# Attention/MoE pipeline of a fused layer: moving early projection, transpose and router results to a different PSUM bank, reordering each engine's steady loop, and regrouping the input loads

A Trainium2 kernel in raw Bass, reviewed for correctness before it was run.

## The reference

~~~python
import numpy as np
import jax
import jax.numpy as jnp
def _softmax(x, axis=-1):
    return jax.nn.softmax(x, axis=axis)
def _gelu(x):
    return jax.nn.gelu(x, approximate=True)
def _silu(x):
    return jax.nn.silu(x)
def _sigmoid(x):
    return jax.nn.sigmoid(x)
def _layernorm(x, axis=-1, eps=1e-05):
    m = jnp.mean(x, axis=axis, keepdims=True)
    v = jnp.var(x, axis=axis, keepdims=True)
    return (x - m) / jnp.sqrt(v + eps)
def _scatter_add(tgt, idx, src, axis=0):
    return tgt.at[idx].add(src)
def _segment_sum(src, seg, n):
    return jax.ops.segment_sum(src, seg, n)
kernel_name = 'mk_sandwich_d1_jaxref_r8_6a6fe5'
def setup_inputs(seed: int=0):
    np.random.seed(seed)
    _w = jnp.asarray
    def _L0_attn_setup():
        import jax, jax.numpy as jnp
        import numpy as np
        import math
        H = 16
        SEG = 128
        DIL = 2
        def hilbert_perm(M: int) -> jnp.ndarray:
            g = int(math.ceil(math.sqrt(M)))
            grid = np.arange(g * g).reshape(g, g)
            grid[1::2] = grid[1::2, ::-1]
            flat = grid.reshape(-1)
            flat = flat[flat < M][:M]
            return jnp.asarray(flat, dtype=jnp.int32)
        key = jax.random.key(seed)
        kx, kq, ko = jax.random.split(key, 3)
        B, M, D = (4, 512, 128)
        x = jax.random.normal(kx, (B, M, D), dtype=jnp.float32)
        w_qkv = jax.random.normal(kq, (3 * D, D), dtype=jnp.float32) * D ** (-0.5)
        w_out = jax.random.normal(ko, (D, D), dtype=jnp.float32) * D ** (-0.5)
        return {'x': x, 'w_qkv': w_qkv, 'w_out': w_out}
    _L0_attn_in = _L0_attn_setup()
    def _L0_ffn_setup():
        import jax, jax.numpy as jnp
        import numpy as np
        D = 128
        F = 128
        E = 8
        K = 2
        B, T = (2, 256)
        def _moe_forward(x, router_w, w1, w2, shared_gate_up, shared_down, shared_gate_w):
            b, t, d = x.shape
            xf = x.reshape(-1, d)
            n = xf.shape[0]
            logits = xf @ router_w
            probs = jax.nn.softmax(logits, axis=-1)
            topw, topi = jax.lax.top_k(probs, K)
            combine = jnp.zeros((n, E), dtype=probs.dtype).at[jnp.arange(n)[:, None], topi].add(topw)
            h = jax.nn.silu(jnp.einsum('nd,edf->nef', xf, w1))
            ye = jnp.einsum('nef,efd->ned', h, w2)
            routed = jnp.einsum('ne,ned->nd', combine, ye)
            gu = xf @ shared_gate_up
            gate, up = (gu[:, :F], gu[:, F:])
            shared = jax.nn.silu(gate) * up @ shared_down
            shared = jax.nn.sigmoid(xf @ shared_gate_w) * shared
            return (routed + shared).reshape(b, t, d)
        key = jax.random.key(seed)
        ks = jax.random.split(key, 7)
        std = 0.02
        x = jax.random.normal(ks[0], (B, T, D), dtype=jnp.float32)
        router_w = jax.random.normal(ks[1], (D, E), dtype=jnp.float32) * std
        w1 = jax.random.normal(ks[2], (E, D, F), dtype=jnp.float32) * std
        w2 = jax.random.normal(ks[3], (E, F, D), dtype=jnp.float32) * std
        shared_gate_up = jax.random.normal(ks[4], (D, 2 * F), dtype=jnp.float32) * std
        shared_down = jax.random.normal(ks[5], (F, D), dtype=jnp.float32) * std
        shared_gate_w = jax.random.normal(ks[6], (D, 1), dtype=jnp.float32) * std
        return {'x': x, 'router_w': router_w, 'w1': w1, 'w2': w2, 'shared_gate_up': shared_gate_up, 'shared_down': shared_down, 'shared_gate_w': shared_gate_w}
    _L0_ffn_in = _L0_ffn_setup()
    _d = {'L0_attn_x': _L0_attn_in['x'], 'L0_attn_w_qkv': _L0_attn_in['w_qkv'], 'L0_attn_w_out': _L0_attn_in['w_out'], 'L0_ffn_router_w': _L0_ffn_in['router_w'], 'L0_ffn_w1': _L0_ffn_in['w1'], 'L0_ffn_w2': _L0_ffn_in['w2'], 'L0_ffn_shared_gate_up': _L0_ffn_in['shared_gate_up'], 'L0_ffn_shared_down': _L0_ffn_in['shared_down'], 'L0_ffn_shared_gate_w': _L0_ffn_in['shared_gate_w']}
    _x0 = _d['L0_attn_x']
    _d['L0_attn_x'] = jax.random.normal(jax.random.fold_in(jax.random.key(seed), 1), (4, 512, 128), dtype=_x0.dtype)
    del _x0
    return _d
def reference(L0_attn_x, L0_attn_w_qkv, L0_attn_w_out, L0_ffn_router_w, L0_ffn_w1, L0_ffn_w2, L0_ffn_shared_gate_up, L0_ffn_shared_down, L0_ffn_shared_gate_w):
    def _L0_attn_ref(x, w_qkv, w_out):
        import jax, jax.numpy as jnp
        import numpy as np
        import math
        H = 16
        SEG = 128
        DIL = 2
        def hilbert_perm(M: int) -> jnp.ndarray:
            g = int(math.ceil(math.sqrt(M)))
            grid = np.arange(g * g).reshape(g, g)
            grid[1::2] = grid[1::2, ::-1]
            flat = grid.reshape(-1)
            flat = flat[flat < M][:M]
            return jnp.asarray(flat, dtype=jnp.int32)
        B, M, Dm = x.shape
        hd = Dm // H
        scale = hd ** (-0.5)
        S = M // SEG
        qkv = x @ w_qkv.T
        qkv = qkv.reshape(B, M, 3, H, hd)
        q = qkv[:, :, 0].transpose(0, 2, 1, 3)
        k = qkv[:, :, 1].transpose(0, 2, 1, 3)
        v = qkv[:, :, 2].transpose(0, 2, 1, 3)
        perm = hilbert_perm(M)
        qh = q[:, :, perm]
        kh = k[:, :, perm]
        vh = v[:, :, perm]
        qh = qh.reshape(B, H, S, SEG, hd)
        kd = kh.reshape(B, H, S, SEG, hd)[:, :, :, ::DIL]
        vd = vh.reshape(B, H, S, SEG, hd)[:, :, :, ::DIL]
        scores = jnp.einsum('bhsqd,bhskd->bhsqk', qh * scale, kd)
        attn = jax.nn.softmax(scores, axis=-1)
        o = jnp.einsum('bhsqk,bhskd->bhsqd', attn, vd)
        o = o.reshape(B, H, M, hd).transpose(0, 2, 1, 3).reshape(B, M, Dm)
        return o @ w_out.T
    def _L0_ffn_ref(x, router_w, w1, w2, shared_gate_up, shared_down, shared_gate_w):
        import jax, jax.numpy as jnp
        import numpy as np
        D = 128
        F = 128
        E = 8
        K = 2
        B, T = (2, 256)
        def _moe_forward(x, router_w, w1, w2, shared_gate_up, shared_down, shared_gate_w):
            b, t, d = x.shape
            xf = x.reshape(-1, d)
            n = xf.shape[0]
            logits = xf @ router_w
            probs = jax.nn.softmax(logits, axis=-1)
            topw, topi = jax.lax.top_k(probs, K)
            combine = jnp.zeros((n, E), dtype=probs.dtype).at[jnp.arange(n)[:, None], topi].add(topw)
            h = jax.nn.silu(jnp.einsum('nd,edf->nef', xf, w1))
            ye = jnp.einsum('nef,efd->ned', h, w2)
            routed = jnp.einsum('ne,ned->nd', combine, ye)
            gu = xf @ shared_gate_up
            gate, up = (gu[:, :F], gu[:, F:])
            shared = jax.nn.silu(gate) * up @ shared_down
            shared = jax.nn.sigmoid(xf @ shared_gate_w) * shared
            return (routed + shared).reshape(b, t, d)
        return _moe_forward(x, router_w, w1, w2, shared_gate_up, shared_down, shared_gate_w)
    x = L0_attn_x
    x = x + _layernorm(_L0_attn_ref(_layernorm(x, axis=-1), L0_attn_w_qkv, L0_attn_w_out), axis=-1)
    x = x + _layernorm(_L0_ffn_ref(_layernorm(x, axis=-1), L0_ffn_router_w, L0_ffn_w1, L0_ffn_w2, L0_ffn_shared_gate_up, L0_ffn_shared_down, L0_ffn_shared_gate_w), axis=-1)
    return x
_drawn_inputs = setup_inputs
def setup_inputs(seed=0):
    import zlib
    import numpy as np
    out = dict(_drawn_inputs(seed))
    spreads = {}
    factors = {}
    for name, (base, spread) in spreads.items():
        noise = np.random.default_rng([zlib.crc32(name.encode()), seed]).standard_normal(out[name].shape)
        drawn = base * np.exp(spread * noise) if base else spread * noise
        out[name] = jnp.asarray(drawn.astype(out[name].dtype))
    for name, factor in factors.items():
        out[name] = (out[name] * factor).astype(out[name].dtype)
    return out
~~~

## The kernel before

This version passed the check below.

Parts that the change does not touch are left out, as marked.

~~~python
import math
from contextlib import ExitStack
import concourse.bass as bass
from concourse import mybir
F32 = mybir.dt.float32
F32R = mybir.dt.float32r
U32 = mybir.dt.uint32
ACT = mybir.ActivationFunctionType
ALU = mybir.AluOpType
AX = mybir.AxisListType
P = 128
B, T, D = 4, 512, 128
NT = T // P
H, HD = 16, 8
G = 4
HG = H // G
KEYS = 64
KB = NT * KEYS
SNAKE = 23
E = 8
RC = E + 2
VW = 32
QSCALE = float(HD) ** -0.5
EPS = 1e-5
MROW = 96
C_ID, C_SEL = 0, P
C_HM = C_SEL + G * 8 * 32
C_ONE = C_HM + HG
C_VM = C_ONE + G * HG
C_VB = C_VM + 2
C_IO = C_VB + VW
C_END = C_IO + E
# ... lines 33 to 48 left out
def program(nc, x, w_qkv, w_out, router_w, w1, w2, gate_up, down, gate_w, consts, out):
    rows, tail = snake_parts()
    with ExitStack() as ctx:
        def sb(name, shape, dt=F32):
            return ctx.enter_context(nc.sbuf_tensor(name, shape, dt))
        def sem(name):
            return ctx.enter_context(nc.semaphore(name))
        cst = sb("cst", [P, C_END])
        sel = sb("sel", [P, G, 8, 32], F32R)
        X = sb("X", [P, B, NT, D])
        XN = sb("XN", [P, 2, NT, D])
# ... lines 60 to 82 left out
        Y = sb("Y", [P, NT, D])
        O = sb("O", [P, 2, NT, D])
        oT = sb("oT", [P, T])
        TR = sb("TR", [P, B, NT, D])
        X3 = sb("X3", [P, NT, D])
        XH = sb("XH", [P, B, T], F32R)
        XL = sb("XL", [P, B, T], F32R)
# ... lines 90 to 105 left out
        FO = XN
        LG = sb("LG", [P, B, NT, RC])
        DL = sb("DL", [P, B, NT, E + 1])
        EX = sb("EX", [P, B, NT, E + 1])
        EZ = sb("EZ", [P, B, NT])
        PB = sb("PB", [P, B, NT, E])
        M8 = sb("M8", [P, B, NT, 8])
        I8 = sb("I8", [P, B, NT, 8], U32)
        EQ = sb("EQ", [P, B, 2, NT, E])
        CW = sb("CW", [P, B, NT, E])
        nmx = sb("nmx", [P, B, 3, NT])
        SG = sb("SG", [P, B, NT])
        mh = sb("mh", [P, B, NT])
        ST = sb("ST", [P, 4, B, NT, 6])
        MV = sb("MV", [P, 4, B, NT, 2])
        VE = sb("VE", [P, 4, B, NT])
        RS = sb("RS", [P, 4, B, NT])
        NM = sb("NM", [P, 4, B, NT])
# ... lines 124 to 126 left out
        ps = [ctx.enter_context(nc.psum_tensor(f"bank{i}", [P, 512], F32)) for i in range(8)]
        S1, S2 = ps[0:2], ps[2:4]
        PA, PBk = ps[4], ps[5]
        PC, PD = ps[6], ps[7]
        names = ("ld_cst ld_wqkv ld_wout ld_w1 ld_w2 ld_gu ld_dwn ld_rw "
                 "selr kones vones mzero nhalf_set base_set wT woT_ps wTh wTl woTr "
                 "w1hs w1ls guhs guls rwhs rwls rwz "
                 "xn xT_ps xh xl qc xk qh ql kc kh kl v_ps vb qs_ps qs ks_ps ks kb_d kb_p "
                 "s1 mx mq mT_ps mev s2 ex pv avc at rd on oT_ps oTs y tr x3n x3T_ps x3h x3l rt lg "
                 "nx dl ez sm rs8 pb m8 i8 eq eqs cw z1 sg "
                 "yc h th_s sh0 sh hp ys ya yb pa fa f1 f2 mh_s step").split()
        S = {n: sem(n) for n in names}
        ld_x = [sem(f"ld_x{b}") for b in range(B)]
        st, ag, ve, pw, nm = ([sem(f"{n}{k}") for k in range(4)] for n in ("st", "ag", "ve", "pw", "nm"))
        stored = [sem(f"stored{b}") for b in range(B)]
        ld_id, kdma = sem("ld_id"), sem("kdma")
        ident = cst[:, C_ID:C_ID + P]
        x_v = x.rearrange("b (t p) d -> b p t d", p=P)
        out_v = out.rearrange("b (t p) d -> b p t d", p=P)
        def bank(t, n, w=P):
            return t[:, 0:n * w].rearrange("p (n w) -> p n w", n=n)
        def s2_bank(n):
            return n % 2 if n < 8 * (B - 1) else 0
        def snake(src, dst):
            s = src[:, 0:rows * SNAKE].rearrange("p (r two c) -> p r two c", two=2, c=SNAKE)
            d = dst[:, 0:rows * SNAKE].rearrange("p (r two c) -> p r two c", two=2, c=SNAKE)
            return [(s[:, :, 0], d[:, :, 0]), (s[:, :, 1, ::-1], d[:, :, 1]), (src[:, tail:T], dst[:, tail:T])]
        def wait_weighted(engine, m):
            name, value = weighted(m)
            engine.wait_ge(S[name], value)
        block = ctx.enter_context(nc.Block())
        @block.sync
        def _(sp):
            sp.dma_start(wqkv_n[:], w_qkv.rearrange("(c p) d -> p c d", p=P)).then_inc(S["ld_wqkv"], 16)
            sp.dma_start(cst[:, P:C_END], consts[:, P:C_END]).then_inc(S["ld_cst"], 16)
            for b in range(1, B):
                sp.dma_start(X[:, b], x_v[b]).then_inc(ld_x[b], 16)
            sp.dma_start(w1n[:], w1.rearrange("e d f -> d e f")).then_inc(S["ld_w1"], 16)
            sp.dma_start(w2n[:], w2.rearrange("e f d -> f e d")).then_inc(S["ld_w2"], 16)
            sp.wait_ge(S["kones"], 1)
            for u in range(2):
                for s in range(NT):
                    sp.dma_start(Kb[MROW:P, u, :, s].bitcast(F32), kone[MROW:P].bitcast(F32)).then_inc(kdma, 16)
            for b in range(B):
                sp.wait_ge(S["f2"], NT * (b + 1))
                sp.dma_start(out_v[b], FO[:, b % 2]).then_inc(stored[b], 16)
            for b in range(B):
                sp.wait_ge(stored[b], 16)
        @block.gpsimd
        def _(pool):
            nc.gpsimd.memset(nhalf[:], -0.5).then_inc(S["nhalf_set"], 1)
            nc.gpsimd.memset(base[:, :, 0:E], math.e).then_inc(S["base_set"], 1)
            nc.gpsimd.memset(base[:, :, E:E + 1], 1 / math.e).then_inc(S["base_set"], 1)
            nc.gpsimd.memset(rwn[:, E + 1:RC], 0.0).then_inc(S["rwz"], 1)
            nc.gpsimd.memset(Mq[:].bitcast(F32), 0.0).then_inc(S["mzero"], 1)
            def w_low(lo, full, hi, hs_, n, signal):
                pool.wait_ge(hs_, n)
                nc.gpsimd.tensor_tensor(lo, full, hi.bitcast(F32), ALU.subtract).then_inc(signal, 1)
            def k_blocks(b):
                pool.wait_ge(S["ld_cst"], 16)
# ... lines 187 to 205 left out
            def router_exp(b):
                pool.wait_ge(S["base_set"], 2)
                pool.wait_ge(S["dl"], 2 * (b + 1))
                nc.gpsimd.tensor_tensor(EX[:, b], base[:], DL[:, b], ALU.pow).then_inc(S["ez"], 2)
            def powers(k, b, n=1):
                pool.wait_ge(ve[k], b + n)
                if k == 0 and b == 0:
                    pool.wait_ge(S["nhalf_set"], 1)
                for c in range(b, b + n):
                    nc.gpsimd.tensor_tensor(RS[:, k, c], VE[:, k, c], nhalf[:], ALU.pow).then_inc(pw[k], 1)
            powers(0, 0)
            powers(0, 1)
            key_columns(0)
            k_blocks(0)
            powers(0, 2)
            powers(0, 3)
            key_columns(1)
            k_blocks(1)
            w_low(rwl[:], rwn[:], rwh[:], S["rwhs"], 1, S["rwls"])
            w_low(gul[:], gun[:], guh[:], S["guhs"], 1, S["guls"])
            def add_weighted(b):
                for j in (1, 2):
                    pool.wait_ge(S["yb"], weighted((E + 1) * b + 2 * j + 2)[1])
                    if j == 2:
                        pool.wait_ge(S["pa"], 2 * b + 1)
                    nc.gpsimd.tensor_tensor(Tm[:, 0], Tm[:, 0], Tm[:, j], ALU.add).then_inc(S["pa"], 1)
            for i in range(B):
                if i >= 1:
                    powers(1, i - 1)
                    powers(2, i - 1)
                if i == B - 1:
                    add_weighted(0)
# ... lines 238 to 242 left out
            for b in range(B):
                powers(3, b)
                if b == 0:
                    powers(1, B - 1)
                    powers(2, B - 1)
                    router_exp(B - 2)
                if b == 1:
# ... lines 250 to 253 left out
        def _(pe):
            mm, tp = nc.tensor.matmul, nc.tensor.transpose
            def weights_T():
                pe.wait_ge(ld_id, 16)
                pe.wait_ge(S["ld_wqkv"], 16)
                for c in range(3):
                    i = tp(PC[:, c * P:(c + 1) * P], wqkv_n[:, c], ident)
                i.then_inc(S["wT"], 1)
                pe.wait_ge(S["ld_wout"], 16)
                tp(PD[:, 0:P], wout_n[:], ident).then_inc(S["woT_ps"], 1)
            def x_T(b):
                if b >= 1:
                    pe.wait_ge(S["qs"], G * b - 1)
                for t in range(NT):
                    pe.wait_ge(S["xn"], NT * b + t + 1)
                    i = tp(PA[:, t * P:(t + 1) * P], XN[:, b % 2, t], ident)
                i.then_inc(S["xT_ps"], 1)
            def split3(out_, wh, wl, vh, vl):
                mm(out_, wh, vh, start=True, stop=False)
                mm(out_, wl, vh, start=False, stop=False)
                return mm(out_, wh, vl, start=False, stop=True)
            def qkv(b):
                pe.wait_ge(S["xh"], 3 * (b + 1))
# ... lines 277 to 282 left out
                split3(PBk[:], wqkvh[:, 0], wqkvl[:, 0], xTh[:], xTl[:]).then_inc(S["qc"], 1)
                split3(PA[:, 0:KB], wqkvh[:, 1], wqkvl[:, 1], xTh[:, 0:T:2], xTl[:, 0:T:2]).then_inc(S["kc"], 1)
            def select_k(b):
                if b == 0:
# ... lines 287 to 298 left out
            def select_q(b, g):
                if g < 2:
                    pe.wait_ge(S["ks"], 2 * b + g + 1)
                else:
                    pe.wait_ge(S["qs"], G * b + g - 1)
                o = (PA, PBk)[g % 2][0:MROW, :]
                mm(o, sel[:, g, 0:3], qch[:], start=True, stop=False)
                mm(o, sel[:, g, 2:5], qcl[:], start=False, stop=True).then_inc(S["qs_ps"], 1)
            def values(b):
                pe.wait_ge(S["qs"], G * b + G)
                pe.wait_ge(S["xk"], 2 * b + 2)
                for s in range(NT):
                    o = PBk[:, s * P:(s + 1) * P]
                    mm(o, xkh[:, s], wqkvh[:, 2], start=True, stop=False)
                    mm(o, xkh[:, s], wqkvl[:, 2], start=False, stop=False)
                    i = mm(o, xkl[:, s], wqkvh[:, 2], start=False, stop=True)
                i.then_inc(S["v_ps"], 1)
            def scores_q(b, s):
                for half in range(2):
                    n = (b * NT + s) * 2 + half
                    if half == 0:
                        pe.wait_ge(S["qs"], G * (b + 1))
                        pe.wait_ge(S["kb_d"], HG * (b + 1))
                    else:
                        pe.wait_ge(S["kb_p"], 2 * (b + 1))
                    if n >= 2:
                        pe.wait_ge(S["mx"], n - 1)
                    if s == 1 and b >= 2:
                        if half == 0:
                            pe.wait_ge(S["yc"], b - 1)
                        elif b >= 3:
                            pe.wait_ge(S["lg"], b - 2)
                    for j in range(2):
                        g = 2 * half + j
                        i = mm(S1[n % 2][:, j * 256:(j + 1) * 256], Qs[0:MROW, b % 2, g, s * P:(s + 1) * P],
                               Kb[0:MROW, b % 2, g, s], start=True, stop=True)
                    i.then_inc(S["s1"], 1)
            def max_T(b):
                pe.wait_ge(S["mq"], 2 * (b + 1))
                if b >= 1:
                    pe.wait_ge(S["avc"], NT * b)
                for s in range(NT):
                    i = tp(PC[:, s * P:(s + 1) * P], Mq[:, b % 2, s].bitcast(F32), ident)
                i.then_inc(S["mT_ps"], 1)
            def scores_k(b, s, halves=(0, 1)):
                for half in halves:
                    n = (b * NT + s) * 2 + half
                    pe.wait_ge(S["mev"], 2 * b + half + 1)
                    if b == 0 and s == 0 and half == 0:
                        pe.wait_ge(kdma, 16 * 2 * NT)
                    if n >= 2:
                        pe.wait_ge(S["ex"], n if b == B - 1 else n - 1)
                    for j in range(4):
                        g, pr = 2 * half + j // 2, j % 2
                        i = mm(S2[s2_bank(n)][:, j * P:(j + 1) * P],
                               Kb[:, b % 2, g, s, 2 * pr:2 * pr + 2],
                               Qs[:, b % 2, g, s * P:(s + 1) * P], start=True, stop=True)
                    i.then_inc(S["s2"], 1)
            def attend(b, s):
                if s == 0:
                    pe.wait_ge(S["mev"], 2 * b + 2)
# ... lines 360 to 363 left out
                for half in range(2):
                    n = (b * NT + s) * 2 + half
                    pe.wait_ge(S["ex"], n + 1)
                    for j in range(4):
                        i = mm(PC[j * VW:(j + 1) * VW, (s % 2) * 2 * P + half * P:(s % 2) * 2 * P + (half + 1) * P],
                               Vb[:, b % 2, s, half * 4 + j], Pr[:, n % 4, j], start=True, stop=True)
                i.then_inc(S["pv"], 1)
            def attend_T(b, s):
                pe.wait_ge(S["avc"], NT * b + s + 1)
                if s == 0 and b >= 1:
                    pe.wait_ge(S["oTs"], b)
                if s == 2:
                    pe.wait_ge(S["on"], 2 * b + 1)
                for half in range(2):
                    c = (s % 2) * 2 * P + half * P
                    i = tp(PD[:, c:c + P], AVs[:, s % 2, half * P:(half + 1) * P], ident)
                i.then_inc(S["at"], 1)
            def output_T(b):
                pe.wait_ge(S["on"], 2 * (b + 1))
                for s in range(NT):
                    i = tp(PD[:, s * P:(s + 1) * P], O[:, b % 2, s], ident)
                i.then_inc(S["oT_ps"], 1)
            def project(b):
                pe.wait_ge(S["oTs"], b + 1)
                if b < B - 1:
                    pe.wait_ge(S["mx"], 8 * (b + 2) + (b + 2 < B))
                else:
                    wait_weighted(pe, E - 1)
                for s in range(NT):
                    i = mm(S1[0][:, s * P:(s + 1) * P], oT[:, s * P:(s + 1) * P], woT[:], start=True, stop=True)
                i.then_inc(S["y"], 1)
            def moe_in(b):
                pe.wait_ge(S["x3n"], NT * (b + 1))
                pe.wait_ge(S["mx"], min(8 * (b + 3) + 2, 8 * B))
                for s in range(NT):
                    i = tp(S1[1][:, s * P:(s + 1) * P], X3[:, s], ident)
                i.then_inc(S["x3T_ps"], 1)
            def router(b):
                pe.wait_ge(S["x3h"], b + 1)
                pe.wait_ge(S["x3l"], b + 1)
                pe.wait_ge(S["rwhs"], 1)
                pe.wait_ge(S["rwls"], 1)
                for s in range(NT):
                    xh, xl = XH[:, b, s * P:(s + 1) * P], XL[:, b, s * P:(s + 1) * P]
                    o = S1[1][:, s * RC:(s + 1) * RC]
                    mm(o, xh, rwh[:], start=True, stop=False)
                    mm(o, xh, rwl[:], start=False, stop=False)
                    i = mm(o, xl, rwh[:], start=False, stop=True)
                i.then_inc(S["rt"], 1)
            weights_T()
            x_T(0)
            qkv(0)
            select_k(0)
            for g in range(G):
                select_q(0, g)
            scores_q(0, 0)
            x_T(1)
            values(0)
            scores_q(0, 1)
            qkv(1)
            scores_q(0, 2)
            select_k(1)
            scores_q(0, 3)
            for g in range(G):
                select_q(1, g)
            for i in range(B - 1):
                p1 = i + 2 < B
                max_T(i)
                scores_q(i + 1, 0)
                if i >= 1:
                    output_T(i - 1)
                if i >= 2:
                    moe_in(i - 2)
                scores_k(i, 0)
                values(i + 1)
                if i >= 1:
                    project(i - 1)
                scores_k(i, 1)
                if i >= 2:
                    router(i - 2)
                attend(i, 0)
                scores_q(i + 1, 1)
                if p1:
                    x_T(i + 2)
                scores_k(i, 2)
                attend_T(i, 0)
                attend(i, 1)
                scores_q(i + 1, 2)
                if p1:
                    qkv(i + 2)
                scores_k(i, 3)
                attend_T(i, 1)
                attend(i, 2)
                if p1:
                    select_k(i + 2)
                scores_q(i + 1, 3)
                attend_T(i, 2)
                attend(i, 3)
                if p1:
                    for g in range(G):
                        select_q(i + 2, g)
                attend_T(i, 3)
            def hidden(n, wh, wl, b):
                if b == 0:
                    if n == 0:
                        pe.wait_ge(S["vb"], NT * B)
                        pe.wait_ge(S["qs"], G * B)
                    elif n >= 2:
                        pe.wait_ge(S["sh0"], max(1, n - 2))
                        if n == 3:
                            pe.wait_ge(S["hp"], 1)
                elif n < E + 5:
                    if n == E + 2:
                        pe.wait_ge(S["ex"], 8 * B)
                    elif n == E + 3:
                        pe.wait_ge(S["sh0"], E)
                    else:
                        wait_weighted(pe, E)
                else:
                    m = n - 3
                    pe.wait_ge(S["sh"], sh_count(m))
                    if m % (E + 2) == 1:
                        pe.wait_ge(S["hp"], m // (E + 2) + 1)
                split3(ps[hidden_bank(n)][:], wh, wl, XH[:, b], XL[:, b]).then_inc(S["h"], 1)
            def outputs(n, lhs, w):
                if n < E + 1:
                    if n == 0:
                        pe.wait_ge(S["ex"], 8 * (B - 1))
                    elif n == 1:
                        pe.wait_ge(S["yc"], B - 1)
                    else:
                        wait_weighted(pe, n - 2)
# ... lines 496 to 520 left out
            pe.wait_ge(S["ld_w2"], 16)
            pe.wait_ge(S["ld_dwn"], 16)
            max_T(i)
            gate(0)
# ... lines 525 to 567 left out
            for b in range(1, B):
                if b == 1:
                    project(B - 1)
                expert_h(b, 0)
                shared_o(b)
                for e in range(E):
                    if e + 1 < E:
                        expert_h(b, e + 1)
                    elif b + 1 < B:
                        gate(b + 1)
                        up(b + 1)
                    expert_o(b, e)
                    if b == 1 and e == 5:
                        moe_in(B - 1)
                    if b == 1 and e == 7:
                        router(B - 1)
        @block.scalar
        def _(act):
            A = nc.scalar.activation
            act.dma_start(X[:, 0], x_v[0]).then_inc(ld_x[0], 16)
            act.dma_start(cst[:, 0:P], consts[:, 0:P]).then_inc(ld_id, 16)
            act.dma_start(wout_n[:], w_out).then_inc(S["ld_wout"], 16)
            act.dma_start(gun[:], gate_up.rearrange("d (c f) -> d c f", c=2)).then_inc(S["ld_gu"], 16)
            act.dma_start(dwn[:], down).then_inc(S["ld_dwn"], 16)
            act.dma_start(rwn[:, 0:E], router_w).then_inc(S["ld_rw"], 16)
            act.dma_start(rwn[:, E:E + 1], gate_w).then_inc(S["ld_rw"], 16)
            def normalise_x(b):
                act.wait_ge(nm[0], b + 1)
                act.wait_ge(ld_x[b], 16)
                if b >= 2:
                    act.wait_ge(S["xT_ps"], b - 1)
                for t in range(NT):
                    A(XN[:, b % 2, t], X[:, b, t], ACT.Identity, scale=RS[:, 0, b, t:t + 1],
                      bias=NM[:, 0, b, t:t + 1]).then_inc(S["xn"], 1)
            def x_high(b):
                act.wait_ge(S["xT_ps"], b + 1)
                if b >= 1:
                    act.wait_ge(S["kc"], b)
                    act.wait_ge(S["xk"], 2 * b)
                for s_, d_ in snake(PA, xTh):
                    A(d_, s_, ACT.Copy).then_inc(S["xh"], 1)
            def max_rows(b, half):
                act.wait_ge(S["mT_ps"], b + 1)
                src = PC[MROW:P, 0:T].unsqueeze(1).to_broadcast([P - MROW, 2, T])
                if b >= 2:
                    act.wait_ge(S["s2"], 8 * (b - 1))
                A(Qs[MROW:P, b % 2, 2 * half:2 * half + 2], src, ACT.Copy).then_inc(S["mev"], 1)
            def qk_high(b):
                act.wait_ge(S["qc"], b + 1)
                if b >= 1:
                    act.wait_ge(S["qs_ps"], G * b)
                A(qch[:], PBk[:], ACT.Copy, scale=QSCALE).then_inc(S["qh"], 1)
                act.wait_ge(S["kc"], b + 1)
                if b >= 1:
                    act.wait_ge(S["ks_ps"], 2 * b)
                A(kch[:], PA[:, 0:KB], ACT.Copy).then_inc(S["kh"], 1)
            def o_copy(b):
                act.wait_ge(S["oT_ps"], b + 1)
                if b >= 1:
                    act.wait_ge(S["y"], b)
                A(oT[:], PD[:], ACT.Copy).then_inc(S["oTs"], 1)
            def y_copy(b):
                act.wait_ge(S["y"], b + 1)
                if b >= 1:
                    act.wait_ge(S["tr"], NT * b)
                A(Y[:], bank(S1[0], NT), ACT.Copy).then_inc(S["yc"], 1)
            def q_rows(b, g):
                if b >= 2:
                    act.wait_ge(S["s2"], 8 * (b - 1))
                act.wait_ge(S["qs_ps"], G * b + g + 1)
                A(Qs[0:MROW, b % 2, g], (PA, PBk)[g % 2][0:MROW, :], ACT.Copy).then_inc(S["qs"], 1)
            def k_rows(b, half):
                act.wait_ge(S["ks_ps"], 2 * b + half + 1)
                if b >= 1:
                    act.wait_ge(*((S["kb_d"], HG * b) if half == 0 else (S["kb_p"], 2 * b)))
                A(Ks[0:MROW, 2 * half:2 * half + 2], (PA, PBk)[half][0:MROW, :].rearrange(
                    "p (g n) -> p g n", g=2), ACT.Copy).then_inc(S["ks"], 1)
            def attended(b, s):
                n = NT * b + s
                act.wait_ge(S["pv"], n + 1)
                if n >= 2:
                    act.wait_ge(S["at"], n - 1)
                A(AVs[:, s % 2], PC[:, (s % 2) * 2 * P:(s % 2 + 1) * 2 * P], ACT.Copy).then_inc(S["avc"], 1)
            def exps(b, s, halves=(0, 1)):
                for half in halves:
                    n = (b * NT + s) * 2 + half
                    act.wait_ge(S["s2"], n + 1)
                    if n >= 4:
                        act.wait_ge(S["pv"], (n - 4) // 2 + 1)
                    A(Pr[:, n % 4], bank(S2[s2_bank(n)], 4), ACT.Exp).then_inc(S["ex"], 1)
            def normalise_3(b):
                act.wait_ge(nm[2], b + 1)
                if b >= 1:
                    act.wait_ge(S["x3T_ps"], b)
                for t in range(NT):
                    A(X3[:, t], TR[:, b, t], ACT.Identity, scale=RS[:, 2, b, t:t + 1],
                      bias=NM[:, 2, b, t:t + 1]).then_inc(S["x3n"], 1)
            def x3_high(b):
                act.wait_ge(S["x3T_ps"], b + 1)
                A(XH[:, b], S1[1][:], ACT.Copy).then_inc(S["x3h"], 1)
            def router_exp(b):
                act.wait_ge(S["dl"], 2 * (b + 1))
                A(EX[:, b, :, 0:E], DL[:, b, :, 0:E], ACT.Exp).then_inc(S["ez"], 1)
                A(EX[:, b, :, E:E + 1], DL[:, b, :, E:E + 1], ACT.Exp, scale=-1.0).then_inc(S["ez"], 1)
            act.wait_ge(S["nhalf_set"], 1)
            A(warm[:], nhalf[:, 0:1], ACT.Exp)
            normalise_x(0)
            act.wait_ge(S["wT"], 1)
            A(wqkvh[:], bank(PC, 3), ACT.Copy).then_inc(S["wTh"], 1)
            x_high(0)
            act.wait_ge(S["woT_ps"], 1)
            A(woT[:], PD[:, 0:P], ACT.Copy).then_inc(S["woTr"], 1)
            act.wait_ge(S["ld_cst"], 16)
            A(kone[MROW:P], cst[MROW:P, C_ONE:C_ONE + G * HG].rearrange("p (g h) -> p g h", g=G).unsqueeze(3)
              .to_broadcast([P - MROW, G, HG, KEYS]), ACT.Copy).then_inc(S["kones"], 1)
            qk_high(0)
            k_rows(0, 0)
# ... lines 685 to 688 left out
            x_high(1)
            act.wait_ge(S["ld_rw"], 32)
            act.wait_ge(S["rwz"], 1)
            A(rwh[:], rwn[:], ACT.Copy).then_inc(S["rwhs"], 1)
            act.wait_ge(S["ld_gu"], 16)
            A(guh[:], gun[:], ACT.Copy).then_inc(S["guhs"], 1)
            qk_high(1)
            k_rows(1, 0)
            k_rows(1, 1)
            for g in range(G):
                q_rows(1, g)
            normalise_x(2)
            for i in range(B - 1):
                p1 = i + 2 < B
                max_rows(i, 0)
                max_rows(i, 1)
                if i >= 1:
                    o_copy(i - 1)
                exps(i, 0)
                if i >= 2:
                    x3_high(i - 2)
                if i >= 1:
                    y_copy(i - 1)
                exps(i, 1)
                attended(i, 0)
                if p1:
                    x_high(i + 2)
                exps(i, 2)
                attended(i, 1)
                exps(i, 3)
                if p1:
                    qk_high(i + 2)
                if i >= 1:
                    normalise_3(i - 1)
                attended(i, 2)
                if p1:
                    k_rows(i + 2, 0)
                    k_rows(i + 2, 1)
                attended(i, 3)
                if p1:
                    for g in range(G):
                        q_rows(i + 2, g)
# ... lines 731 to 734 left out
                if i == 0:
                    act.wait_ge(S["ld_w1"], 16)
                    A(w1h[:], w1n[:], ACT.Copy).then_inc(S["w1hs"], 1)
            def tanh(k):
                n, m = (0, 0) if k < 0 else (k + 2, k + 1)
# ... lines 740 to 827 left out
        def _(dve):
            V = nc.vector
# ... lines 830 to 846 left out
            def stats_x(b):
                dve.wait_ge(ld_x[b], 16)
                stats(0, b, [X[:, b, t] for t in range(NT)])
            def x_low(b):
                dve.wait_ge(S["xh"], 3 * (b + 1))
                if b >= 1:
                    dve.wait_ge(S["kc"], b)
                    dve.wait_ge(S["xk"], 2 * b)
                for (s_, d_), (_, h_) in zip(snake(PA, xTl), snake(PA, xTh)):
                    V.tensor_tensor(d_, s_, h_.bitcast(F32), ALU.subtract).then_inc(S["xl"], 1)
            def qk_low(b):
                dve.wait_ge(S["qh"], b + 1)
                V.scalar_tensor_tensor(out=qcl[:], in0=PBk[:], scalar=QSCALE, in1=qch[:].bitcast(F32),
                                       op0=ALU.mult, op1=ALU.subtract).then_inc(S["ql"], 1)
                dve.wait_ge(S["kh"], b + 1)
                V.tensor_tensor(kcl[:], PA[:, 0:KB], kch[:].bitcast(F32), ALU.subtract).then_inc(S["kl"], 1)
            def v_blocks(b):
                dve.wait_ge(S["v_ps"], b + 1)
                if b >= 2:
# ... lines 866 to 871 left out
            def k_blocks(b):
# ... lines 873 to 875 left out
                for h in range(HG):
                    V.tensor_scalar(Kb[0:MROW, b % 2, 0:2, :, h].rearrange("p g s k -> p (g s) k"),
                                    Ks[0:MROW, 0:2].bitcast(F32).rearrange("p g (s k) -> p (g s) k", k=KEYS),
                                    cst[0:MROW, C_HM + h:C_HM + h + 1], None, ALU.mult).then_inc(S["kb_d"], 1)
            def maxima(b, s):
                for half in range(2):
                    n = (b * NT + s) * 2 + half
                    dve.wait_ge(S["s1"], n + 1)
                    V.tensor_reduce(negm[:, b % 2, s, 8 * half:8 * half + 8], bank(S1[n % 2], 8, KEYS), AX.X,
                                    ALU.max, negate=True).then_inc(S["mx"], 1)
            def max_split(b):
                dve.wait_ge(S["mx"], 8 * (b + 1))
                if b == 0:
                    dve.wait_ge(S["mzero"], 1)
                V.tensor_copy(Mq[:, b % 2, :, MROW:MROW + H], negm[:, b % 2]).then_inc(S["mq"], 1)
                dve.wait_ge(S["mq"], 2 * b + 1)
                V.tensor_tensor(Mq[:, b % 2, :, MROW + H:P], negm[:, b % 2],
                                Mq[:, b % 2, :, MROW:MROW + H].bitcast(F32), ALU.subtract).then_inc(S["mq"], 1)
            def divide(b, c):
                dve.wait_ge(S["at"], NT * b + 2 * c + 2)
# ... lines 896 to 898 left out
                V.tensor_tensor(O[:, b % 2, 2 * c:2 * c + 2].rearrange("p s (j two d) -> p (s j) two d", two=2, d=HD),
                                o[:, :, 0:2 * HD].rearrange("p j (two d) -> p j two d", two=2),
                                rden[:, b % 2, c].unsqueeze(3).to_broadcast([P, H, 2, HD]),
                                ALU.mult).then_inc(S["on"], 1)
            def residual(b):
                dve.wait_ge(S["yc"], b + 1)
                stats(1, b, [Y[:, t] for t in range(NT)])
            def residual2(b):
                neg_mean(1, b)
                for t in range(NT):
                    V.scalar_tensor_tensor(out=TR[:, b, t], in0=Y[:, t], scalar=RS[:, 1, b, t:t + 1],
                                           in1=X[:, b, t], op0=ALU.mult, op1=ALU.add).then_inc(S["tr"], 1)
                dve.wait_ge(S["tr"], NT * (b + 1))
                stats(2, b, [TR[:, b, t] for t in range(NT)])
            def x3_low(b):
                dve.wait_ge(S["x3h"], b + 1)
                V.tensor_tensor(XL[:, b], S1[1][:], XH[:, b].bitcast(F32), ALU.subtract).then_inc(S["x3l"], 1)
            def route(b):
                dve.wait_ge(S["rt"], b + 1)
                V.tensor_copy(LG[:, b], bank(S1[1], NT, RC)).then_inc(S["lg"], 1)
                dve.wait_ge(S["lg"], b + 1)
                V.tensor_reduce(nmx[:, b, 0], LG[:, b, :, 0:E], AX.X, ALU.max, negate=True).then_inc(S["nx"], 1)
                dve.wait_ge(S["nx"], b + 1)
                V.tensor_tensor(DL[:, b, :, 0:E], LG[:, b, :, 0:E], nmx[:, b, 0].unsqueeze(2).to_broadcast([P, NT, E]),
                                ALU.add).then_inc(S["dl"], 1)
                V.tensor_copy(DL[:, b, :, E:E + 1], LG[:, b, :, E:E + 1]).then_inc(S["dl"], 1)
            def route2(b):
                def wide(a):
                    return a.unsqueeze(2).to_broadcast([P, NT, E])
                dve.wait_ge(S["ez"], 2 * (b + 1))
                V.tensor_scalar(EZ[:, b], EX[:, b, :, E], 1.0, None, ALU.add).then_inc(S["sm"], 1)
# ... lines 930 to 951 left out
            dve.wait_ge(S["wTh"], 1)
            V.tensor_tensor(wqkvl[:], bank(PC, 3), wqkvh[:].bitcast(F32), ALU.subtract).then_inc(S["wTl"], 1)
            x_low(0)
            neg_mean(0, 1)
            dve.wait_ge(S["ld_cst"], 16)
            V.tensor_copy(sel[:].rearrange("p g b c -> p (g b c)"), cst[:, C_SEL:C_HM]).then_inc(S["selr"], 1)
            qk_low(0)
            for u in range(2):
                V.tensor_copy(Vb[:, u].rearrange("p s j c -> p (s j) c"), cst[:, C_VB:C_VB + VW].unsqueeze(1)
                              .to_broadcast([P, NT * H // 2, VW])).then_inc(S["vones"], 1)
            k_blocks(0)
            stats_x(2)
            maxima(0, 0)
            neg_mean(0, 2)
            x_low(1)
            dve.wait_ge(S["vones"], 2)
            v_blocks(0)
            maxima(0, 1)
            qk_low(1)
            maxima(0, 2)
            stats_x(3)
            maxima(0, 3)
            max_split(0)
            k_blocks(1)
            neg_mean(0, 3)
            for i in range(B - 1):
                p1 = i + 2 < B
                maxima(i + 1, 0)
                if i >= 2:
                    x3_low(i - 2)
                v_blocks(i + 1)
                if i >= 1:
                    residual(i - 1)
                if i >= 2:
                    route(i - 2)
                maxima(i + 1, 1)
                if i >= 1:
                    residual2(i - 1)
                if p1:
                    x_low(i + 2)
                divide(i, 0)
                maxima(i + 1, 2)
                if p1:
                    qk_low(i + 2)
                if i >= 1:
                    neg_mean(2, i - 1)
                maxima(i + 1, 3)
                max_split(i + 1)
                if p1:
                    k_blocks(i + 2)
                divide(i, 1)
                if i >= 2:
                    route2(i - 2)
# ... lines 1005 to 1025 left out
            def finish(b):
                dve.wait_ge(pw[3], b + 1)
                V.tensor_tensor(mh[:, b], MV[:, 3, b, :, 0], RS[:, 3, b], ALU.mult).then_inc(S["mh_s"], 1)
                for t in range(NT):
                    V.scalar_tensor_tensor(out=acc[:, b, t], in0=acc[:, b, t], scalar=RS[:, 3, b, t:t + 1],
                                           in1=TR[:, b, t], op0=ALU.mult, op1=ALU.add).then_inc(S["f1"], 1)
                    if t == 0:
                        dve.wait_ge(S["mh_s"], 2 * b + 1)
                        V.tensor_tensor(mh[:, b], NM[:, 1, b], mh[:, b], ALU.subtract).then_inc(S["mh_s"], 1)
            def silu_0(k):
                n, m = (0, 0) if k < 0 else (k + 2, k + 1)
# ... lines 1037 to 1124 left out
_INS = ["L0_attn_x", "L0_attn_w_qkv", "L0_attn_w_out", "L0_ffn_router_w", "L0_ffn_w1", "L0_ffn_w2",
        "L0_ffn_shared_gate_up", "L0_ffn_shared_down", "L0_ffn_shared_gate_w"]
def kernel(**inputs):
# ... lines 1128 to 1133 left out
    for n, a in named:
        arrays[f"in_{n}"] = a
        args.append(nc.dram_tensor(f"in_{n}", a.shape, mybir.dt.from_np(a.dtype), kind="ExternalInput").ap())
    out = nc.dram_tensor("out", (B, T, D), F32, kind="ExternalOutput").ap()
# ... lines 1138 to 1141 left out
~~~

## The change

The output projections of batches 0 and 1, and the MoE transpose and router logits of batch 0, move from the two score banks `S1` into `PA`, which is idle between the query selection of one batch and the input transpose of the next. Score matmuls then no longer wait for `yc` and `lg`, so the loop bodies of PE, ACT and DVE are reordered to issue scores and maxima earlier. All weight loads go to the sync queue in the order of need, which leaves the ACT queue with only the first input and the identity. `powers(0, 3)` moves behind the second batch's key work on GpSimd.

~~~diff
--- before.py
+++ after.py
@@ -144,8 +144,12 @@
         x_v = x.rearrange("b (t p) d -> b p t d", p=P)
         out_v = out.rearrange("b (t p) d -> b p t d", p=P)
         def bank(t, n, w=P):
             return t[:, 0:n * w].rearrange("p (n w) -> p n w", n=n)
+        def y_bank(b):
+            return PA if b + 1 < B - 1 else S1[0]
+        def x3_bank(b):
+            return PA if b + 2 < B - 1 else S1[1]
         def s2_bank(n):
             return n % 2 if n < 8 * (B - 1) else 0
         def snake(src, dst):
             s = src[:, 0:rows * SNAKE].rearrange("p (r two c) -> p r two c", two=2, c=SNAKE)
@@ -157,13 +161,19 @@
         block = ctx.enter_context(nc.Block())
         @block.sync
         def _(sp):
             sp.dma_start(wqkv_n[:], w_qkv.rearrange("(c p) d -> p c d", p=P)).then_inc(S["ld_wqkv"], 16)
+            sp.dma_start(X[:, 1], x_v[1]).then_inc(ld_x[1], 16)
             sp.dma_start(cst[:, P:C_END], consts[:, P:C_END]).then_inc(S["ld_cst"], 16)
-            for b in range(1, B):
+            sp.dma_start(wout_n[:], w_out).then_inc(S["ld_wout"], 16)
+            for b in range(2, B):
                 sp.dma_start(X[:, b], x_v[b]).then_inc(ld_x[b], 16)
+            sp.dma_start(rwn[:, 0:E], router_w).then_inc(S["ld_rw"], 16)
+            sp.dma_start(rwn[:, E:E + 1], gate_w).then_inc(S["ld_rw"], 16)
+            sp.dma_start(gun[:], gate_up.rearrange("d (c f) -> d c f", c=2)).then_inc(S["ld_gu"], 16)
             sp.dma_start(w1n[:], w1.rearrange("e d f -> d e f")).then_inc(S["ld_w1"], 16)
             sp.dma_start(w2n[:], w2.rearrange("e f d -> f e d")).then_inc(S["ld_w2"], 16)
+            sp.dma_start(dwn[:], down).then_inc(S["ld_dwn"], 16)
             sp.wait_ge(S["kones"], 1)
             for u in range(2):
                 for s in range(NT):
                     sp.dma_start(Kb[MROW:P, u, :, s].bitcast(F32), kone[MROW:P].bitcast(F32)).then_inc(kdma, 16)
@@ -217,11 +227,11 @@
             powers(0, 1)
             key_columns(0)
             k_blocks(0)
             powers(0, 2)
-            powers(0, 3)
             key_columns(1)
             k_blocks(1)
+            powers(0, 3)
             w_low(rwl[:], rwn[:], rwh[:], S["rwhs"], 1, S["rwls"])
             w_low(gul[:], gun[:], guh[:], S["guhs"], 1, S["guls"])
             def add_weighted(b):
                 for j in (1, 2):
@@ -263,8 +273,10 @@
                 tp(PD[:, 0:P], wout_n[:], ident).then_inc(S["woT_ps"], 1)
             def x_T(b):
                 if b >= 1:
                     pe.wait_ge(S["qs"], G * b - 1)
+                if b >= 3:
+                    pe.wait_ge(S["yc"], b - 2)
                 for t in range(NT):
                     pe.wait_ge(S["xn"], NT * b + t + 1)
                     i = tp(PA[:, t * P:(t + 1) * P], XN[:, b % 2, t], ident)
                 i.then_inc(S["xT_ps"], 1)
@@ -322,13 +334,8 @@
                     else:
                         pe.wait_ge(S["kb_p"], 2 * (b + 1))
                     if n >= 2:
                         pe.wait_ge(S["mx"], n - 1)
-                    if s == 1 and b >= 2:
-                        if half == 0:
-                            pe.wait_ge(S["yc"], b - 1)
-                        elif b >= 3:
-                            pe.wait_ge(S["lg"], b - 2)
                     for j in range(2):
                         g = 2 * half + j
                         i = mm(S1[n % 2][:, j * 256:(j + 1) * 256], Qs[0:MROW, b % 2, g, s * P:(s + 1) * P],
                                Kb[0:MROW, b % 2, g, s], start=True, stop=True)
@@ -384,29 +391,34 @@
                     i = tp(PD[:, s * P:(s + 1) * P], O[:, b % 2, s], ident)
                 i.then_inc(S["oT_ps"], 1)
             def project(b):
                 pe.wait_ge(S["oTs"], b + 1)
-                if b < B - 1:
-                    pe.wait_ge(S["mx"], 8 * (b + 2) + (b + 2 < B))
+                if b < B - 2:
+                    pe.wait_ge(S["qs"], G * (b + 3))
+                elif b < B - 1:
+                    pe.wait_ge(S["mx"], 8 * B)
                 else:
                     wait_weighted(pe, E - 1)
                 for s in range(NT):
-                    i = mm(S1[0][:, s * P:(s + 1) * P], oT[:, s * P:(s + 1) * P], woT[:], start=True, stop=True)
+                    i = mm(y_bank(b)[:, s * P:(s + 1) * P], oT[:, s * P:(s + 1) * P], woT[:], start=True, stop=True)
                 i.then_inc(S["y"], 1)
             def moe_in(b):
                 pe.wait_ge(S["x3n"], NT * (b + 1))
-                pe.wait_ge(S["mx"], min(8 * (b + 3) + 2, 8 * B))
+                if b < B - 3:
+                    pe.wait_ge(S["yc"], b + 2)
+                else:
+                    pe.wait_ge(S["mx"], 8 * B)
                 for s in range(NT):
-                    i = tp(S1[1][:, s * P:(s + 1) * P], X3[:, s], ident)
+                    i = tp(x3_bank(b)[:, s * P:(s + 1) * P], X3[:, s], ident)
                 i.then_inc(S["x3T_ps"], 1)
             def router(b):
                 pe.wait_ge(S["x3h"], b + 1)
                 pe.wait_ge(S["x3l"], b + 1)
                 pe.wait_ge(S["rwhs"], 1)
                 pe.wait_ge(S["rwls"], 1)
                 for s in range(NT):
                     xh, xl = XH[:, b, s * P:(s + 1) * P], XL[:, b, s * P:(s + 1) * P]
-                    o = S1[1][:, s * RC:(s + 1) * RC]
+                    o = x3_bank(b)[:, s * RC:(s + 1) * RC]
                     mm(o, xh, rwh[:], start=True, stop=False)
                     mm(o, xh, rwl[:], start=False, stop=False)
                     i = mm(o, xl, rwh[:], start=False, stop=True)
                 i.then_inc(S["rt"], 1)
@@ -428,30 +440,30 @@
                 select_q(1, g)
             for i in range(B - 1):
                 p1 = i + 2 < B
                 max_T(i)
-                scores_q(i + 1, 0)
                 if i >= 1:
                     output_T(i - 1)
+                scores_q(i + 1, 0)
+                scores_k(i, 0)
+                if i >= 1:
+                    project(i - 1)
+                scores_q(i + 1, 1)
+                scores_k(i, 1)
+                attend(i, 0)
                 if i >= 2:
                     moe_in(i - 2)
-                scores_k(i, 0)
                 values(i + 1)
-                if i >= 1:
-                    project(i - 1)
-                scores_k(i, 1)
-                if i >= 2:
-                    router(i - 2)
-                attend(i, 0)
-                scores_q(i + 1, 1)
                 if p1:
                     x_T(i + 2)
+                scores_q(i + 1, 2)
                 scores_k(i, 2)
                 attend_T(i, 0)
                 attend(i, 1)
-                scores_q(i + 1, 2)
                 if p1:
                     qkv(i + 2)
+                if i >= 2:
+                    router(i - 2)
                 scores_k(i, 3)
                 attend_T(i, 1)
                 attend(i, 2)
                 if p1:
@@ -467,8 +479,10 @@
                 if b == 0:
                     if n == 0:
                         pe.wait_ge(S["vb"], NT * B)
                         pe.wait_ge(S["qs"], G * B)
+                        pe.wait_ge(S["yc"], B - 2)
+                        pe.wait_ge(S["lg"], B - 3)
                     elif n >= 2:
                         pe.wait_ge(S["sh0"], max(1, n - 2))
                         if n == 3:
                             pe.wait_ge(S["hp"], 1)
@@ -585,13 +599,8 @@
         def _(act):
             A = nc.scalar.activation
             act.dma_start(X[:, 0], x_v[0]).then_inc(ld_x[0], 16)
             act.dma_start(cst[:, 0:P], consts[:, 0:P]).then_inc(ld_id, 16)
-            act.dma_start(wout_n[:], w_out).then_inc(S["ld_wout"], 16)
-            act.dma_start(gun[:], gate_up.rearrange("d (c f) -> d c f", c=2)).then_inc(S["ld_gu"], 16)
-            act.dma_start(dwn[:], down).then_inc(S["ld_dwn"], 16)
-            act.dma_start(rwn[:, 0:E], router_w).then_inc(S["ld_rw"], 16)
-            act.dma_start(rwn[:, E:E + 1], gate_w).then_inc(S["ld_rw"], 16)
             def normalise_x(b):
                 act.wait_ge(nm[0], b + 1)
                 act.wait_ge(ld_x[b], 16)
                 if b >= 2:
@@ -629,9 +638,9 @@
             def y_copy(b):
                 act.wait_ge(S["y"], b + 1)
                 if b >= 1:
                     act.wait_ge(S["tr"], NT * b)
-                A(Y[:], bank(S1[0], NT), ACT.Copy).then_inc(S["yc"], 1)
+                A(Y[:], bank(y_bank(b), NT), ACT.Copy).then_inc(S["yc"], 1)
             def q_rows(b, g):
                 if b >= 2:
                     act.wait_ge(S["s2"], 8 * (b - 1))
                 act.wait_ge(S["qs_ps"], G * b + g + 1)
@@ -663,9 +672,9 @@
                     A(X3[:, t], TR[:, b, t], ACT.Identity, scale=RS[:, 2, b, t:t + 1],
                       bias=NM[:, 2, b, t:t + 1]).then_inc(S["x3n"], 1)
             def x3_high(b):
                 act.wait_ge(S["x3T_ps"], b + 1)
-                A(XH[:, b], S1[1][:], ACT.Copy).then_inc(S["x3h"], 1)
+                A(XH[:, b], x3_bank(b)[:], ACT.Copy).then_inc(S["x3h"], 1)
             def router_exp(b):
                 act.wait_ge(S["dl"], 2 * (b + 1))
                 A(EX[:, b, :, 0:E], DL[:, b, :, 0:E], ACT.Exp).then_inc(S["ez"], 1)
                 A(EX[:, b, :, E:E + 1], DL[:, b, :, E:E + 1], ACT.Exp, scale=-1.0).then_inc(S["ez"], 1)
@@ -704,14 +713,14 @@
                 max_rows(i, 1)
                 if i >= 1:
                     o_copy(i - 1)
                 exps(i, 0)
-                if i >= 2:
-                    x3_high(i - 2)
                 if i >= 1:
                     y_copy(i - 1)
                 exps(i, 1)
                 attended(i, 0)
+                if i >= 2:
+                    x3_high(i - 2)
                 if p1:
                     x_high(i + 2)
                 exps(i, 2)
                 attended(i, 1)
@@ -911,12 +920,12 @@
                 dve.wait_ge(S["tr"], NT * (b + 1))
                 stats(2, b, [TR[:, b, t] for t in range(NT)])
             def x3_low(b):
                 dve.wait_ge(S["x3h"], b + 1)
-                V.tensor_tensor(XL[:, b], S1[1][:], XH[:, b].bitcast(F32), ALU.subtract).then_inc(S["x3l"], 1)
+                V.tensor_tensor(XL[:, b], x3_bank(b)[:], XH[:, b].bitcast(F32), ALU.subtract).then_inc(S["x3l"], 1)
             def route(b):
                 dve.wait_ge(S["rt"], b + 1)
-                V.tensor_copy(LG[:, b], bank(S1[1], NT, RC)).then_inc(S["lg"], 1)
+                V.tensor_copy(LG[:, b], bank(x3_bank(b), NT, RC)).then_inc(S["lg"], 1)
                 dve.wait_ge(S["lg"], b + 1)
                 V.tensor_reduce(nmx[:, b, 0], LG[:, b, :, 0:E], AX.X, ALU.max, negate=True).then_inc(S["nx"], 1)
                 dve.wait_ge(S["nx"], b + 1)
                 V.tensor_tensor(DL[:, b, :, 0:E], LG[:, b, :, 0:E], nmx[:, b, 0].unsqueeze(2).to_broadcast([P, NT, E]),
@@ -976,24 +985,24 @@
             neg_mean(0, 3)
             for i in range(B - 1):
                 p1 = i + 2 < B
                 maxima(i + 1, 0)
+                maxima(i + 1, 1)
+                if i >= 1:
+                    residual(i - 1)
+                v_blocks(i + 1)
                 if i >= 2:
                     x3_low(i - 2)
-                v_blocks(i + 1)
-                if i >= 1:
-                    residual(i - 1)
-                if i >= 2:
-                    route(i - 2)
-                maxima(i + 1, 1)
+                if p1:
+                    x_low(i + 2)
+                maxima(i + 1, 2)
                 if i >= 1:
                     residual2(i - 1)
                 if p1:
-                    x_low(i + 2)
+                    qk_low(i + 2)
                 divide(i, 0)
-                maxima(i + 1, 2)
-                if p1:
-                    qk_low(i + 2)
+                if i >= 2:
+                    route(i - 2)
                 if i >= 1:
                     neg_mean(2, i - 1)
                 maxima(i + 1, 3)
                 max_split(i + 1)
~~~

## The check

The check is the build for the chip, then a run in the instruction-level simulator with its race detector on. The run must end, and the outputs must be finite and agree with the reference within bounds. The ways it can end:

A. it passes
B. a data race: two accesses to the same memory (SBUF, PSUM or DRAM) that nothing orders, a PSUM bank conflict among them
C. a semaphore race: a wait that different increments can meet, or an increment or clear that is not ordered with a wait and can change what the wait sees
D. deadlock or hang: instructions wait on each other for ever, whether the build finds the cycle, the simulator stops, or the run times out
E. NaN or inf turns up in an output or on the way
F. wrong values: finite, but they differ from the reference by more than the check allows
G. a read of memory that was never written or still holds another tile's data, or an access out of bounds
H. the build refuses the kernel: no space, an operand or instruction that the hardware rules do not allow, or a check of the builder such as low-precision accumulation
I. the chip stops the program with an error

## The review, before the run

Sizes: B = NT = G = HG = 4, and the steady loop runs i = 0, 1, 2. `y_bank` is `PA` for b = 0, 1 and `S1[0]` for b = 2, 3. `x3_bank` is `PA` for b = 0 only, otherwise `S1[1]`.

**PA, trip i = 1.** The last earlier readers are `q_rows(2,0)` and `q_rows(2,2)`. `project(0)` waits `qs >= G*(b+3)` = 12, which is all of `q_rows(2,*)`. The DVE reads in `qk_low(2)` precede `select_k(2)` and `select_q(2,*)`, which reuse the same bank. `y_copy(0)` reads after `y >= 1`. The next writer is `x_T(3)`, with the new `yc >= b - 2` = 1. `x_T(1)` and `x_T(2)` come before any projection and need no such wait.

**PA, trip i = 2.**
- `project(1)` waits `qs >= 16`, and `y_copy(1)` reads.
- `moe_in(0)` waits `yc >= b + 2` = 2, so it cannot overwrite y of batch 1.
- `x3_high(0)` and `x3_low(0)` read, and `router(0)` waits `x3h >= 1` and `x3l >= 1`.
- `route(0)` reads after `rt >= 1`.
- The next user is the MoE phase. `hidden` at n == 0 gains `yc >= B - 2` = 2 and `lg >= B - 3` = 1, which are exactly those two reads.

All engine pairs on this bank are ordered.

**S1.** The removed `yc`/`lg` waits in `scores_q` guarded only project(0), project(1) and moe_in(0)/router(0), none of which still uses `S1`. `project(2)` and `moe_in(1..2)` wait `mx >= 32`, as before. Score reuse is still covered by `mx >= n - 1`.

**Deadlock, i = 1.**
- PE runs output_T(0), scores_q(2,0), scores_k(1,0), project(0). project(0) needs `o_copy(0)`, which ACT runs before `exps(1,0)`.
- DVE takes both early maxima before `residual(0)`. scores_q(2,1) follows project(0) and needs only `mx` 17 and 18, given by maxima(2,0).
- `x_low(3)` needs `x_high(3)`, which follows `attended(1,0)`. PE runs attend(1,0) before x_T(3).
- `qk_low(3)` now precedes `divide(1,0)`. `qk_high(3)` follows `exps(1,3)`, which needs `pv >= 6`, that is attend(1,1), and no divide. `divide(1,0)` needs `at >= 6`; attended(1,1) precedes exps(1,3) on ACT.
- `normalise_3(0)` waits for neg_mean(2,0), after divide(1,0). attend_T(1,1) does not depend on normalise_3.

**Deadlock, i = 2.** moe_in(0) needs `x3n >= 4`, given at i = 1. x3_high(0) stands before exps(2,2), and moe_in(0) before scores_k(2,2). x3_low(0) follows v_blocks(3), whose values(3) comes right after moe_in(0). router(0) therefore gets `x3l` before scores_k(2,3). route(0) follows divide(2,0), whose attend_T(2,1) comes after router(0). No cycle appears.

**GpSimd.** The later residual2 delays `powers(2, i-1)`. The next key columns are needed only by the following trip's `values`. `powers(0,3)` now waits behind k_blocks(1). That needs `k_rows(1,*)`, which depends on DVE work ahead of neg_mean(0,3).

**Other buffers.** Y: `tr >= NT*b` is unchanged. X3: `x3T_ps >= b`. oT: `y >= b`. PD: output_T moves earlier but keeps `on >= 2(b+1)`. PBk: values, x_T and qkv keep their relative order, and v_blocks still precedes x_low in the loop.

**Loads.** Each destination is still loaded once and each semaphore keeps its total (`ld_rw` is 32). Nothing on the sync queue blocks before `kones`.

**Numerics and build.** Values, shapes and dtypes are unchanged. Each output fits one 2 KiB bank, and router groups run in sequence, each with `start=True`. The Trainium skill's PSUM page says a first matmul clears has-written bits, not data, across its bank, so sequential groups are safe.

**Least trust.** The unshown waits in `key_columns(1)`. Before, `powers(0,3)` put GpSimd behind stats_x(3), and so behind v_blocks(0) and values(0). If the `xkh`/`xkl` reuse relied on that rather than an explicit `v_ps` wait, a race would now open. Many visible reuses carry their own wait, so an explicit one is likely.

Chances: A 86, B 6, C 1, D 4, E 0.5, F 1, G 0.5, H 0.5, I 0.5.

Forecast: A

## The result

The version passed the check.

## Which parts matter

Each of these was run through the same check:

- the change without its part at lines 393 to 448 (from `i = mm(S1[0][:, s * P:(s + 1) * P], oT[:, s * P:(s + 1) * P], woT[:], `) of the kernel before: deadlocked ("DeadlockException: Deadlock detected! / simulate(): machine quiescent with 23 timeline(s) still parked — deadlock: /   core 0 I-129: parked on SemWait { wait: SyncWait { sync_type: semaphore, id: 142, ant_name: Some("ks"), wait_mode: sem_ge_imm, wait_value: Some(6), wait_reg: None }, receive_overhead_ns: 8 }")
- the change without its part at lines 451 to 593 (from `scores_q(i + 1, 2)`) of the kernel before: failed with a data race ("RaceCondition: Single-core race (core 0) / WRITE(wout_n) without proper synchronization with prior op WRITE(wout_n) that updates ld_wout to 16, but this WRITE only waited on ld_wout >= 0. Both are SDMA packets (numbered per (queue, engine) ring, over the whole run, in the order their producers registered them): prior is packets on HWDGE queue of Activation (qActDynamicHW) engines 0,1,2,3,4,5,6,7,8,9,10,11,12,13,14,15 (#2 on engine 0); current is packets on HWDGE queue of SP (qSPDynamicHW) engines 0,1,2,3,4,5,6,7,8,9,10,11,12,13,14,15 (#3 on engine 0): di")

## Why

The change moves three results to another PSUM bank, so each wait that guarded the old place has to reappear at the new one. It also reorders the loop bodies of PE, ACT and DVE, so no wait may point at something later in its own chain.

**PA, writers and readers.**
- `project(0)` and `project(1)` wait `pe.wait_ge(S["qs"], G * (b + 3))`, that is 12 and 16. These counts mean that all of `q_rows(2, *)` or `q_rows(3, *)` are done, those that read the bank (g = 0 and 2) among them.
- `y_copy` reads after `S["y"]`.
- The next writer after y of batch 0 is `x_T(3)`, held by `pe.wait_ge(S["yc"], b - 2)`, that is 1.
- The next writer after y of batch 1 is `moe_in(0)`, held by `yc >= b + 2`, that is 2.
- `router(0)` waits for `x3h` and `x3l`, so both readers of the transpose are done before it overwrites the bank.
- `hidden` at n == 0 then waits `yc >= 2` and `lg >= 1`.

Had the wait in `x_T` been forgotten, no printed PE wait in trip i = 1 would put `y_copy(0)` before `x_T(3)`. `attend(1, 0)` needs `ex >= 10`, which `exps(1, 0)` gives, and that stands ahead of `y_copy(0)` on ACT. The transposes could then overwrite y (not run).

**S1 and the removed waits.** Only batches 2 and 3 of `project`, and 1 to 3 of `moe_in` and `router`, still use `S1`. In the steady loop those two banks now belong to the scores alone, which `mx >= n - 1` guards.

Dropping the old `lg` wait was also necessary. In trip i = 2, PE runs `scores_q(3, 1)` before `router(0)`. The old line `pe.wait_ge(S["lg"], b - 2)` would park PE there for `lg >= 1`. The holder is `route(0)` on DVE, which waits for `rt` from `router(0)` further down the same PE stream. That is a cycle (not run).

**Order of the streams.** DVE takes `maxima(i + 1, 0)`, `maxima(i + 1, 1)` and later `maxima(i + 1, 2)`. PE supplies the matching scores in the same order, each before anything that, in the printed lines, depends on the DVE work behind them.

**What the two partial runs show.** Both are splices across moved statements.

In the first, the new `scores_q(i + 1, 2)` goes away while its deletion further down stays, so that call vanishes. `s1` for batch 1 then stops at 12 before `scores_q(1, 3)`. In trip i = 0, DVE parks in `maxima(1, 2)`, which needs `s1 >= 13`. `qk_low(2)` stands behind it, and the key rows of batch 2 probably depend on that work through `select_k(2)`, most of whose lines are left out. The reported wait is `ks` at 6. `select_q(2, 1)` has that value, but it stands after `scores_q(1, 3)` on PE, which needs `mx >= 13` while `mx` stops at 12. The reported waiter is therefore probably in a line left out.

In the second, the deleted ACT loads come back beside the new SP loads. `wout_n` is written from both queues with no wait between, and the race detector names exactly that. This confirms for `wout_n` that a load added on SP has to be removed from ACT.

**Not settled.** Neither run isolates the new `yc` and `lg` waits, the bank choice or the GpSimd move. `hidden_bank`, `key_columns` and some PE waits are left out, so for those places the pass is the only evidence.

## On a chip

The simulator pass does not show whether the reordering makes the kernel faster, nor the numeric error on silicon; nothing shown measures either. The Trainium skill's PSUM page says that two engines on the same bank and quadrant at once raise an error, so on a chip `PA` depends on the `qs`, `yc`, `x3h`, `x3l` and `lg` waits in the code. That the waits in the code suffice there too rests on the code and the simulator alone.

## The review in hindsight

The forecast was right. The step that decided it was the bank-by-bank count for `PA`: `qs` 12 and 16 before `project`, `yc` 1 before `x_T(3)`, `yc` 2 before `moe_in(0)`, `x3h` and `x3l` 1 before `router(0)`, then `yc` 2 and `lg` 1 before `hidden`. That list names the next printed writer of the bank after each moved result, with the read it must follow.

The line "Each destination is still loaded once" also proved to matter. The run that brought the ACT loads back failed with a race on `wout_n`.

One real gap lies in the S1 paragraph. It shows that the `yc` and `lg` waits were no longer needed, but not that `lg` had to go: with `router(0)` now behind `scores_q(3, 1)` on PE, keeping it would close a cycle.

The place given least trust, `key_columns(1)`, rests on lines left out. The pass answers it, but no printed line does.

## What to carry to other kernels

When a result moves to another PSUM bank, list every earlier reader and every later writer of the new bank and check which wait orders each pair. Then look at the waits left behind at the old bank: after a reorder, one of them can point at something later in the same engine's stream. When calls or loads move within or between streams, count that each occurs exactly once: here a dropped `scores_q` call went with a deadlock, and a doubled load of `wout_n` gave a race between two DMA queues.
